# A change to a kernel

A Trainium2 kernel in Tile for eight cores. Each change is traced through the code before it is run; then its result is given, and at the end why.

## The inputs

From the reference program:

~~~python
kernel_name = 'mk_pixart_seq_d1_seqx_r4_af85eb'
~~~

The reference program's inputs, by name, type and shape, before any split over the cores:

~~~text
x: bfloat16 [4, 512, 256]
cond_1024: bfloat16 [4, 256]
ctx_1024: bfloat16 [4, 1601, 256]
L0_xcond_w_ada: bfloat16 [256, 2304]
L0_xcond_b_ada: bfloat16 [2304]
L0_xcond_w_qkv: bfloat16 [256, 768]
L0_xcond_b_qkv: bfloat16 [768]
L0_xcond_w_so: bfloat16 [256, 256]
L0_xcond_b_so: bfloat16 [256]
L0_xcond_w_q: bfloat16 [256, 256]
L0_xcond_b_q: bfloat16 [256]
L0_xcond_w_kv: bfloat16 [256, 512]
L0_xcond_b_kv: bfloat16 [512]
L0_xcond_w_co: bfloat16 [256, 256]
L0_xcond_b_co: bfloat16 [256]
L0_xcond_w_m1: bfloat16 [256, 2048]
L0_xcond_b_m1: bfloat16 [2048]
L0_xcond_w_m2: bfloat16 [1024, 256]
L0_xcond_b_m2: bfloat16 [256]
~~~

## The kernel

This version passes the check below. Parts that the changes do not touch are left out, as marked.

~~~python
from concourse import bass, mybir
from concourse.masks import make_identity
A = mybir.AluOpType
AF = mybir.ActivationFunctionType
ET = mybir.EngineType
F = mybir.dt.float32
B = mybir.dt.bfloat16
H = mybir.dt.float16
X = mybir.AxisListType.X
C = 256
HID = 1024
LC = 1601
NKT = 13
EPS = 1e-6
CSZ = [100] * 15 + [101]
SPL = [(0, 400), (400, 400), (800, 400), (1200, 401)]
MSC = 256.0
def input_shard_spec():
    bb = ("core_a", "core_b")
    return {
        "x": (bb, None, None),
        "cond_1024": (bb, None),
        "ctx_1024": (bb, None, None),
    }
def kernel(tc, ins, outs):
# ... lines 26 to 30 left out
    W = {k[len("L0_xcond_"):]: v for k, v in ins.items() if k.startswith("L0_xcond_")}
    with tc.sbuf_pool(name="const", bufs=1) as cp, \
# ... lines 33 to 36 left out
        def sbank(dt=F, n=512):
            return psS.tile([128, n if dt == F else 2 * n], dt, name="sb_", tag="S")
# ... lines 39 to 42 left out
        xt = cp.tile([128, 2, C], B, name="xt")
        condc = cp.tile([128, 2], B, name="condc")
        wada = cp.tile([128, 2, 9 * C], B, name="wada")
        wada_v = W["w_ada"][:, :].rearrange("(k p) n -> p k n", p=128)
        brow = cp.tile([96, 128], B, name="brow")
        nc.gpsimd.memset(brow[:], 0.0)
        rows = {}
        def brl(eng, key, ap, r0, n):
            eng.dma_start(out=brow[r0:r0 + n, :], in_=ap.rearrange("(r p) -> r p", p=128))
            rows[key] = r0
        def wload(name, eng, kk):
            n = W[name].shape[1]
            t = cp.tile([128, kk, n], B, name=name)
            eng.dma_start(out=t[:], in_=W[name][:, :].rearrange("(k p) n -> p k n", p=128))
            return t
        rv = lambda ap: ap.rearrange("(o n) -> o n", o=1)
        rowv = cp.tile([1, 9 * C], B, name="rowv")
# ... lines 60 to 67 left out
        ctxs = cp.tile([128, NKT, C], B, name="ctxs")
# ... lines 69 to 85 left out
        wco = wload("w_co", nc.sync, 2)
# ... lines 87 to 90 left out
        bm1r = cp.tile([128, 128], B, name="bm1r")
# ... lines 92 to 94 left out
        wm2 = wload("w_m2", nc.sync, 8)
        padv = lambda t: t[0:1].rearrange("o a (j e) -> o (a j) e", e=32)
        rowh = rowv[0:1, 7 * C:9 * C].rearrange("o (w h d) -> o w h d", w=2, d=16)
        mhalf = cp.tile([128, 1], F, name="mhalf")
        nc.vector.memset(mhalf[:], -0.5)
        zt = cp.tile([128, 512], B, name="zt")
        nc.vector.memset(zt[:], 0.0)
        warm = cp.tile([128, 1], F, name="warm")
        nc.scalar.activation(out=warm[:], in_=mhalf[:], func=AF.Exp)
        ident = cp.tile([128, 128], B, name="ident")
        make_identity(nc, ident[:])
        wsq, wsk, wqp, wkp = [cp.tile([128, 2, 16, 32], B, name=nm) for nm in ("wsq", "wsk", "wqp", "wkp")]
        for t in (wsq, wsk, wkp, wqp):
            nc.vector.memset(t[:], 0.0)
        onesr = cp.tile([128, 128], B, name="onesr")
        nc.vector.memset(onesr[:], 1.0)
        onesb = cp.tile([8, 128], B, name="onesb")
        nc.vector.memset(onesb[:], 0.0)
        nc.vector.memset(onesb[:].rearrange("a (j e) -> a j e", e=32)[:, :, 16:19], 1.0)
        sqrow, skrow, cqrow = [cp.tile([128, 4, 128], B, name=nm) for nm in ("sqrow", "skrow", "cqrow")]
# ... lines 115 to 117 left out
        t3s = cp.tile([128, 16, 32], H, name="t3s")
        nc.vector.memset(t3s[:], 0.0)
        svs = []
        for i in range(2):
            sv = cp.tile([128, 16, 17], B, name=f"sv{i}")
            nc.vector.memset(sv[:, :, 16:17], 1.0)
            svs.append(sv)
        cqz = [cp.tile([128, 4, 4, 128], B, name=f"cqz{i}") for i in range(2)]
        kT = cp.tile([128, 4, NKT * 128], B, name="kT")
        Vc = cp.tile([128, NKT, 16, 17], B, name="Vc")
        nident = cp.tile([128, 128], B, name="nident")
        t3b = [cp.tile([128, 4, 32], B, name=f"t3_{i}") for i in range(2)]
        qz = [[cp.tile([128, 128], B, name=f"qz{j}{e}") for e in range(2)] for j in range(4)]
        nc.vector.memset(cqz[0][:], 0.0)
        nc.vector.memset(kT[:, :, LC:], 0.0)
        identh = cp.tile([128, 128], H, name="identh")
        ind = cp.tile([128, 16, 128], B, name="ind")
        nc.vector.tensor_copy(out=identh[:], in_=ident[:])
        def const_pool():
            nc.gpsimd.memset(Vc[:, :, :, 16:17], 1.0)
            nc.gpsimd.tensor_scalar(out=nident[:], in0=ident[:], scalar1=-1.0, scalar2=0.0, op0=A.mult, op1=A.add)
            nc.gpsimd.memset(cqrow[:], 0.0)
            nc.gpsimd.memset(bz[:], 0.0)
            for t in t3b:
                nc.gpsimd.memset(t[:], 0.0)
            for j in range(4):
                for t in qz[j]:
                    nc.gpsimd.memset(t[:], 0.0)
        def padw(t, src, scale, eng):
            eng.tensor_scalar(out=t[:, :, :, 0:16], in0=src.rearrange("p k (h d) -> p k h d", d=16),
                              scalar1=scale, scalar2=0.0, op0=A.mult, op1=A.add)
        bcol = cp.tile([128, 96], F, name="bcol")
        bcolb = cp.tile([128, 96], B, name="bcolb")
        ce = cp.tile([128, 2], F, name="ce")
        csil = cp.tile([128, 2], B, name="csil")
        csb = cp.tile([128, 2, 128], B, name="csb")
        mc = cp.tile([128, 18], F, name="mc")
        def bias_cols(lo, hi):
            def f():
                bT = sbank(B)
                nc.tensor.transpose(bT[:, lo:hi], brow[lo:hi, :], ident[lo:hi, lo:hi])
                nc.vector.tensor_copy(out=bcol[:, lo:hi], in_=bT[:, lo:hi])
                nc.vector.tensor_copy(out=bcolb[:, lo:hi], in_=bT[:, lo:hi])
            return f
        def dummy(n):
            po = psO.tile([128, 512], F, name="pw", tag="O")
            for _ in range(n):
                nc.tensor.matmul(po[:], lhsT=zt[:, 0:128], rhs=zt[:], start=True, stop=True)
        def bias_ones():
            oT_ = sbank(B)
            nc.tensor.transpose(oT_[:, 0:8], onesb[:], ident[0:8, 0:8])
            r = rows["ck"]
            nc.vector.tensor_tensor(out=bcol[:, r:r + 4], in0=bcol[:, r:r + 4], in1=oT_[:, 0:4], op=A.add)
        def cond_silu():
            nc.scalar.activation(out=ce[:], in_=condc[:], func=AF.Exp, scale=-1.0)
            nc.vector.tensor_scalar(out=ce[:], in0=ce[:], scalar1=1.0, scalar2=None, op0=A.add)
            nc.vector.reciprocal(out=ce[:], in_=ce[:])
            nc.vector.tensor_tensor(out=csil[:], in0=ce[:], in1=condc[:], op=A.mult)
            nc.gpsimd.tensor_copy(out=csb[:], in_=csil[:].unsqueeze(2).to_broadcast([128, 2, 128]))
        def ada_cols(lo, hi):
            pm = sbank()
            for c in range(lo, hi):
                for k in range(2):
                    nc.tensor.matmul(pm[:, c:c + 1], lhsT=wada[:, k, c * 128:(c + 1) * 128],
                                     rhs=csil[:, k:k + 1], start=(k == 0), stop=(k == 1))
            nc.vector.tensor_tensor(out=mc[:, lo:hi], in0=pm[:, lo:hi], in1=bcol[:, lo:hi], op=A.add)
            nc.vector.tensor_scalar(out=mc[:, lo + 2:hi], in0=mc[:, lo + 2:hi], scalar1=1.0, scalar2=None, op0=A.add)
        gB = cp.tile([128, 3, C], B, name="gB")
        browg = cp.tile([1, 3, C], B, name="browg")
        wsog = cp.tile([128, 2, C], B, name="wsog")
        wcog = cp.tile([128, 2, C], B, name="wcog")
        wm2g = cp.tile([128, 8, C], B, name="wm2g")
        bz = cp.tile([128, C], B, name="bz")
        def gate_stages(gi, src, t, kk, key):
            o = 3 * gi + 2
            st = {}
            def a():
                pg = sbank()
                for k in range(2):
                    nc.tensor.matmul(pg[:, 0:C], lhsT=csb[:, k, :], rhs=wada[:, k, o * C:(o + 1) * C],
                                     start=(k == 0), stop=False)
                nc.tensor.matmul(pg[:, 0:C], lhsT=onesr[0:1, :], rhs=rowv[0:1, (3 + gi) * C:(4 + gi) * C], start=False, stop=True)
                nc.scalar.copy(out=gB[:, gi, :], in_=pg[:, 0:C])
            def mul(k):
                def f():
                    nc.gpsimd.tensor_tensor(out=t[:, k:k + 2, :], in0=src[:, k:k + 2, :],
                                            in1=gB[:, gi:gi + 1, :].to_broadcast([128, 2, C]), op=A.mult)
                return f
            def b():
                nc.gpsimd.tensor_tensor(out=browg[0:1, gi, :] if gi < 2 else bz[0:1, :], in0=rowv[0:1, gi * C:(gi + 1) * C],
                                        in1=gB[0:1, gi, :], op=A.mult)
            def c():
                pr = sbank()
                for k in range(2):
                    nc.tensor.matmul(pr[0:1, 0:C], lhsT=bcolb[:, rows[key] + k:rows[key] + k + 1], rhs=t[:, k, :],
                                     start=(k == 0), stop=(k == 1))
                nc.vector.tensor_tensor(out=browg[0:1, gi, :], in0=browg[0:1, gi, :], in1=pr[0:1, 0:C], op=A.add)
            return [a] + [mul(k) for k in range(0, kk, 2)] + [b] + ([c] if key is not None else [])
        def ln_stages(src, i, ci, hT, fast=False):
            st = {}
            def a():
                s6 = wp.tile([128, 6], F, name="st")
                mv = wp.tile([128, 2], F, name="mv")
                rs = wp.tile([128, 1], F, name="rs")
                nc.vector.bn_stats(out=s6[:], in_=src[:, i, :])
                nc.vector.bn_aggr(out=mv[:], in_=s6[:])
                if fast:
                    nc.vector.tensor_scalar(out=rs[:], in0=mv[:, 1:2], scalar1=EPS, scalar2=None, op0=A.add)
                else:
                    nc.gpsimd.tensor_scalar(out=rs[:], in0=mv[:, 1:2], scalar1=EPS, scalar2=1.0, op0=A.add, op1=A.mult)
                nc.gpsimd.tensor_tensor(out=rs[:], in0=rs[:], in1=mhalf[:], op=A.pow)
                st["mv"], st["rs"] = mv, rs
            def b():
                xn = wp.tile([128, C], H, name="xn")
                nc.vector.tensor_scalar(out=xn[:], in0=src[:, i, :], scalar1=st["mv"][:, 0:1], scalar2=st["rs"][:],
                                        op0=A.subtract, op1=A.mult)
                st["xn"] = xn
            def c():
                pts = [sbank(H), sbank(H)] if i == 0 else [sbank(H)] * 2
                for k in range(2):
                    nc.tensor.transpose(pts[k][:, k * 128:(k + 1) * 128], st["xn"][:, k * 128:(k + 1) * 128], identh[:])
                def post():
                    for k in range(2):
                        i_ = pts[k][:, k * 128:(k + 1) * 128]
                        if not fast and (k == 0 or i == 1):
                            nc.scalar.activation(out=hT[:, k, :], in_=i_, func=AF.Identity,
                                                 scale=mc[:, ci + 2 + k:ci + 3 + k], bias=mc[:, ci + k:ci + k + 1])
                        else:
                            nc.vector.tensor_scalar(out=hT[:, k, :], in0=i_, scalar1=mc[:, ci + 2 + k:ci + 3 + k],
                                                    scalar2=mc[:, ci + k:ci + k + 1], op0=A.mult, op1=A.add)
                return post
            return [a, b, c]
        def out_stages(get_po, i, wg, gi, src, dst):
            st = {}
            def a():
                ri = wp.tile([128, 16], F, name="ri")
                on = wp.tile([128, 16, 16], B, name="on")
                pov = get_po()[:, 0:272].rearrange("p (h e) -> p h e", e=17)
                nc.vector.reciprocal(out=ri[:], in_=pov[:, :, 16])
                nc.vector.tensor_tensor(out=on[:], in0=pov[:, :, 0:16], in1=ri[:].unsqueeze(2).to_broadcast([128, 16, 16]),
                                        op=A.mult)
                st["on"] = on
            def b():
                onf = st["on"][:].rearrange("p h d -> p (h d)")
                pt = sbank(B)
                for k in range(2):
                    nc.tensor.transpose(pt[:, k * 128:(k + 1) * 128], onf[:, k * 128:(k + 1) * 128], ident[:])
                def post():
                    oT = wp.tile([128, 256], B, name="oT")
                    nc.scalar.copy(out=oT[:], in_=pt[:, 0:256])
                    st["oT"] = oT
                return post
            def c():
                px = sbank()
                for k in range(2):
                    nc.tensor.matmul(px[:, 0:C], lhsT=st["oT"][:, k * 128:(k + 1) * 128], rhs=wg()[:, k, :],
                                     start=(k == 0), stop=False)
                nc.tensor.matmul(px[:, 0:C], lhsT=onesr[0:1, :], rhs=browg[0:1, gi, :], start=False, stop=True)
                return lambda: nc.vector.tensor_tensor(out=dst[:, i, :], in0=px[:, 0:C], in1=src[:, i, :], op=A.add)
            return [a, b, c]
        x1 = cp.tile([128, 2, C], F, name="x1")
        x2 = cp.tile([128, 2, C], F, name="x2")
        x3 = [cp.tile([128, C], B, name=f"x3_{i}") for i in range(2)]
        hT2 = [cp.tile([128, 2, 128], H, name=f"hT2_{i}") for i in range(2)]
        def proj(wt, hT, pq, a, last=True):
            for k in range(2):
                nc.tensor.matmul(pq, lhsT=wt[:, k, 4 * a:4 * a + 4, :].rearrange("p j e -> p (j e)"), rhs=hT[:, k, :],
                                 start=(k == 0), stop=(k == 1 and last))
        def front_stages(i):
            hT1 = cp.tile([128, 2, 128], H, name=f"hT1_{i}")
            sq = cp.tile([128, 4, 128], H, name=f"sq{i}")
            sk = cp.tile([128, 4, 128], H, name=f"sk{i}")
            mx = cp.tile([128, 4, 4], F, name=f"mx{i}")
            Ps = cp.tile([128, 4, 4, 128], B, name=f"Ps{i}")
            st = {}
            L = ln_stages(xt, i, 0, hT1)
            def mk_proj(wt, row, dst, eng):
                def f():
                    pq = sbank()
                    for a in range(4):
                        proj(wt, hT1, pq[:, a * 128:(a + 1) * 128], a, last=False)
                        nc.tensor.matmul(pq[:, a * 128:(a + 1) * 128], lhsT=row[:, a, :], rhs=onesr[:], start=False, stop=True)
                    return lambda: eng(out=dst[:].rearrange("p a q -> p (a q)"), in_=pq[:])
                return f
            L.append(mk_proj(wsq, sqrow, sq, nc.scalar.copy))
            L.append(mk_proj(wsk, skrow, sk, nc.vector.tensor_copy if i == 0 else nc.scalar.copy))
            def fv():
                pv = sbank()
                for k in range(2):
                    nc.tensor.matmul(pv[:, 0:C], lhsT=hT1[:, k, :], rhs=wqkv[:, k, 2 * C:3 * C], start=(k == 0), stop=(k == 1))
                return lambda: nc.scalar.copy(out=svs[i][:, :, 0:16], in_=pv[:, 0:C].rearrange("p (h d) -> p h d", d=16))
            def mk_s(j):
                def f():
                    ps = sbank()
                    for a in range(4):
                        nc.tensor.matmul(ps[:, a * 128:(a + 1) * 128], lhsT=sq[32 * j:32 * j + 16, a, :],
                                         rhs=sk[32 * j:32 * j + 16, a, :], start=True, stop=True, tile_position=(32 * j, 0))
                    return lambda: nc.vector.tensor_reduce(out=mx[:, :, j], in_=ps[:].rearrange("p (a k) -> p a k", a=4), axis=X, op=A.max)
                return f
            L += [mk_s(0), mk_s(1), mk_s(2), mk_s(3), fv]
            sqa = cp.tile([128, 4, 128], H, name=f"sqa{i}")
            def ft():
                nc.vector.tensor_scalar(out=t3s[:, :, 16], in0=mx[:].rearrange("p a j -> p (a j)"), scalar1=-1.0 / MSC,
                                        scalar2=None, op0=A.mult)
            def fqa():
                pq2 = [sbank() for _ in range(2 - i)]
                for e in range(2):
                    for aa in range(2):
# ... lines 326 to 330 left out
                        nc.tensor.matmul(o_, lhsT=t3s[:, 4 * a:4 * a + 4, :].rearrange("p j e -> p (j e)"),
                                         rhs=identh[:], start=False, stop=True)
                def post():
                    sqf = sqa[:].rearrange("p a q -> p (a q)")
                    if i == 1:
                        nc.scalar.copy(out=sqf, in_=pq2[0][:])
                    else:
                        nc.scalar.copy(out=sqf[:, 0:256], in_=pq2[0][:, 0:256])
                        nc.vector.tensor_copy(out=sqf[:, 256:512], in_=pq2[1][:, 0:256])
                return post
            def mk_st(j):
                def f():
                    ps = sbank()
                    for a in range(4):
                        nc.tensor.matmul(ps[:, a * 128:(a + 1) * 128], lhsT=sk[32 * j:32 * j + 17, a, :],
                                         rhs=sqa[32 * j:32 * j + 17, a, :], start=True, stop=True, tile_position=(32 * j, 0))
                    return lambda: nc.scalar.activation(out=Ps[:, j, :, :].rearrange("p a q -> p (a q)"), in_=ps[:], func=AF.Exp)
                return f
            L += [ft, fqa] + [mk_st(j) for j in range(4)]
            def fpv():
                po = sbank()
                for hh in range(16):
                    nc.tensor.matmul(po[:, hh * 17:hh * 17 + 17], lhsT=Ps[:, hh % 4, hh // 4, :], rhs=svs[i][:, hh, :],
                                     start=True, stop=True)
                st["po"] = po
            L.append(fpv)
            L += out_stages(lambda: st["po"], i, lambda: wsog, 0, xt, x1)
            L += ln_stages(x1, i, 6, hT2[i])
            def mk_fcq(e):
                def f():
                    pq = sbank()
                    for aa in range(2):
                        a = 2 * e + aa
                        o_ = pq[:, aa * 128:(aa + 1) * 128]
                        proj(wqp, hT2[i], o_, a, last=False)
                        nc.tensor.matmul(o_, lhsT=cqrow[:, a, :], rhs=onesr[:], start=False, stop=True)
                    def post():
                        for j in range(4):
                            o_ = cqz[i][32 * j:32 * j + 32, j, 2 * e:2 * e + 2, :].rearrange("p a q -> p (a q)")
                            (nc.scalar.copy if e == 0 or i == 1 else nc.vector.tensor_copy)(out=o_, in_=pq[32 * j:32 * j + 32, 0:256])
                    return post
                return f
            L += [mk_fcq(0), mk_fcq(1)]
            return L
        def run(f):
            p = f()
            if callable(p):
                p()
        po_x = [None, None]
        hT3s = [cp.tile([128, 2, 128], H, name=f"hT3_{i}") for i in range(2)]
        gTs = [cp.tile([128, 8, 128], B, name=f"gT{i}") for i in range(2)]
        def back_stages(i):
            hT3, gT = hT3s[i], gTs[i]
            L = out_stages(lambda: po_x[i], i, lambda: wcog, 1, x1, x2)
            L += ln_stages(x2, i, 12, hT3, i == 1)
            st = {}
            def bias(half, q4, t, o):
                g = 8 * half + 4 * q4
                nc.tensor.matmul(t[:, o:o + 512], lhsT=bm1r[:], rhs=ind[:, g:g + 4, :].rearrange("p c q -> p (c q)"), start=True,
                                 stop=False, skip_group_check=True)
            def mm(half, q4, t, o):
                for k in range(2):
                    for cc in range(4):
                        c = 8 * half + 4 * q4 + cc
                        nc.tensor.matmul(t[:, o + cc * 128:o + (cc + 1) * 128], lhsT=wm1[:, k, c * 128:(c + 1) * 128], rhs=hT3[:, k, :],
                                         start=False, stop=(k == 1), skip_group_check=True)
            def silu(q4, t, o):
                s_ = wp.tile([128, 512], B, name="sl_", bufs=4)
                st["s%d" % q4] = s_
                nc.scalar.activation(out=s_[:], in_=t[:, o:o + 512], func=AF.Silu)
            def mul(q4, t, o):
                nc.vector.tensor_tensor(out=gT[:, 4 * q4:4 * q4 + 4, :].rearrange("p c n -> p (c n)"), in0=st["s%d" % q4][:],
                                        in1=t[:, o:o + 512], op=A.mult)
            def mlp2(e, pz):
                if e == 0:
                    nc.tensor.matmul(pz[:, 0:C], lhsT=ind[:, 0, :], rhs=bz[:], start=True, stop=False)
                for c in range(4 * e, 4 * e + 4):
                    nc.tensor.matmul(pz[:, 0:C], lhsT=gT[:, c, :], rhs=wm2g[:, c, :], start=False, stop=(c == 7))
            def fin(pz, dst=None):
                nc.vector.tensor_tensor(out=(dst or x3[i])[:], in0=pz[:, 0:C], in1=x2[:, i, :], op=A.add)
            return L, dict(bias=bias, mm=mm, silu=silu, mul=mul, mlp2=mlp2, fin=fin)
        ctxT = cp.tile([128, 2, NKT * 128], B, name="ctxT")
        def ctx_t(g, eng):
            def f():
                pt = psY.tile([128, 2048], B, name="pt", tag="Y")
                pv = pt[:, 0:1024].rearrange("p (t k n) -> p t k n", t=4, k=2)
                tn = 4 if g < 3 else 1
                n = 128 if g < 3 else 65
                for t in range(tn):
                    for k in range(2):
                        nc.tensor.transpose(pv[:, t, k, 0:n], ctxs[0:n, 4 * g + t, k * 128:(k + 1) * 128], ident[0:n, 0:n])
                for k in range(2):
                    o_ = ctxT[:, k, 512 * g:512 * g + tn * 128].rearrange("p (t n) -> p t n", n=128)
                    eng(out=o_[:, :, 0:n], in_=pv[:, 0:tn, k, 0:n])
            return f
        def k_piece(a, chunks, big, dve=False):
            def f():
                r = rows["ck"] + a
                pk = psY.tile([128, 1024], F, name="pk", tag="Y") if big else sbank()
                s0 = chunks[0][0]
                for (c0, cn) in chunks:
                    for k in range(2):
                        nc.tensor.matmul(pk[:, c0 - s0:c0 - s0 + cn], lhsT=wkp[:, k, 4 * a:4 * a + 4, :].rearrange("p j e -> p (j e)"),
                                         rhs=ctxT[:, k, c0:c0 + cn], start=(k == 0), stop=(k == 1))
                n = chunks[-1][0] + chunks[-1][1] - s0
                if dve:
                    nc.vector.tensor_scalar(out=kT[:, a, s0:s0 + n], in0=pk[:, 0:n], scalar1=bcol[:, r:r + 1], scalar2=None, op0=A.add)
                else:
                    nc.scalar.activation(out=kT[:, a, s0:s0 + n], in_=pk[:, 0:n], func=AF.Identity, bias=bcol[:, r:r + 1])
            return f
        KCH = [(0, 512), (512, 512), (1024, 512), (1536, 65)]
        def v_piece(t, big, eng):
            def f():
                pv = psY.tile([128, 1024], F, name="pv", tag="Y") if big else sbank()
                tn = 2 if t < 12 else 1
                n = 128 if t < 12 else 65
                for e in range(tn):
                    for k in range(2):
                        nc.tensor.matmul(pv[0:n, e * C:(e + 1) * C], lhsT=ctxT[:, k, (t + e) * 128:(t + e) * 128 + n],
                                         rhs=wkv[:, k, C:2 * C], start=(k == 0), stop=(k == 1))
                eng(out=Vc[0:n, t:t + tn, :, 0:16], in_=pv[0:n, 0:tn * C].rearrange("p (t h d) -> p t h d", t=tn, d=16))
            return f
        vcp, acp = nc.vector.tensor_copy, nc.scalar.copy
        units = [(i, hh) for i in range(2) for hh in range(16)]
        nu = len(units)
        full = [cp.tile([128, 16, 16], B, name=f"full{i}") for i in range(2)]
        m12 = [cp.tile([128, 16, 16], F, name=f"m12_{i}") for i in range(2)]
        ust = [{} for _ in units]
        def a_start(n):
            ust[n]["cand"] = wp.tile([128, 128], F, name="cand", bufs=3)
            ust[n]["S"] = [None] * 4
        def a_mm(n, k):
            i, hh = units[n]
            s0, sn = SPL[k]
            ps = sbank()
            ust[n]["S"][k] = ps
            nc.tensor.matmul(ps[:, 0:sn], lhsT=cqz[i][:, hh % 4, hh // 4, :], rhs=kT[:, hh // 4, s0:s0 + sn], start=True, stop=True)
        def a_max(n, k, e0):
            ps = ust[n]["S"][k]
            o = CSZ[4 * k] * e0
            for e in range(e0, e0 + 2):
                gi = 4 * k + e
                nc.vector.max(out=ust[n]["cand"][:, gi * 8:gi * 8 + 8], in_=ps[:, o:o + CSZ[gi]])
                o += CSZ[gi]
        def a_tail(n, k):
            i, hh = units[n]
            s = ust[n]
            m = m12[i]
            if k == 0:
                nc.vector.max(out=m[:, hh, 0:8], in_=s["cand"][:])
            elif k == 1:
                s["cand2"] = wp.tile([128, 128], F, name="cand2", bufs=3)
                nc.vector.match_replace(out=s["cand2"][:], in_to_replace=m[:, hh, 0:8], in_values=s["cand"][:], imm_value=-3.0e38)
            elif k == 2:
                nc.vector.max(out=m[:, hh, 8:16], in_=s["cand2"][:])
                th = wp.tile([128, 4], F, name="th", bufs=3)
                t3 = t3b[n % 2][:, hh % 4, :]
                g = nc.gpsimd if n < nu - 1 else nc.vector
                t = m[:, hh, 15:16]
                g.tensor_scalar(out=th[:, 0:1], in0=m[:, hh, 0:1], scalar1=1e-6, scalar2=0.0, op0=A.mult, op1=A.add)
                g.tensor_scalar(out=th[:, 1:2], in0=t, scalar1=-2e-6, scalar2=th[:, 0:1], op0=A.mult, op1=A.add)
                g.tensor_scalar(out=th[:, 2:3], in0=th[:, 1:2], scalar1=th[:, 0:1], scalar2=t, op0=A.max, op1=A.subtract)
                g.tensor_copy(out=t3[:, 16:17], in_=th[:, 2:3])
                g.tensor_tensor(out=th[:, 3:4], in0=th[:, 2:3], in1=t3[:, 16:17], op=A.subtract)
                g.tensor_copy(out=t3[:, 17:18], in_=th[:, 3:4])
                g.tensor_tensor(out=t3[:, 18:19], in0=th[:, 3:4], in1=t3[:, 17:18], op=A.subtract)
                g = nc.gpsimd
                g.tensor_scalar(out=full[i][:, hh, :], in0=s["cand"][:].rearrange("p (c e) -> p c e", e=8)[:, :, 7], scalar1=t,
                                scalar2=0.0, op0=A.is_ge, op1=A.add)
        zc = [cp.tile([128, 16], F, name=f"zc{i}") for i in range(2)]
        tz = [cp.tile([128, 16], F, name=f"tz{i}") for i in range(2)]
        okc = [cp.tile([128, 1], B, name=f"okc{i}") for i in range(2)]
        flag = cp.tile([1, 1], mybir.dt.int32, name="flag")
        def z_cand(i):
            st = {}
            def a():
                d_ = wp.tile([128, 16, 16], F, name="zd")
                st["d"] = d_
                nc.gpsimd.tensor_tensor(out=d_[:], in0=m12[i][:], in1=m12[i][:, :, 15:16].to_broadcast([128, 16, 16]), op=A.subtract)
            def b():
                nc.scalar.activation(out=st["d"][:], in_=st["d"][:], func=AF.Exp)
            def c():
                nc.vector.tensor_reduce(out=zc[i][:], in_=st["d"][:], axis=X, op=A.add)
                fl = wp.tile([128, 16], F, name="fl")
                nc.vector.tensor_reduce(out=fl[:], in_=full[i][:], axis=X, op=A.max)
                nc.gpsimd.tensor_scalar(out=fl[:], in0=fl[:], scalar1=-0.6, scalar2=0.6, op0=A.mult, op1=A.add)
                nc.gpsimd.tensor_scalar(out=tz[i][:], in0=zc[i][:], scalar1=0.004, scalar2=0.0, op0=A.mult, op1=A.add)
                nc.gpsimd.tensor_tensor(out=tz[i][:], in0=tz[i][:], in1=fl[:], op=A.add)
                nc.gpsimd.tensor_tensor(out=zc[i][:], in0=zc[i][:], in1=fl[:], op=A.add)
            return [a, b, c]
        def z_check(i):
            pov = po_x[i][:, 0:272].rearrange("p (h e) -> p h e", e=17)
            dz = wp.tile([128, 16], F, name="dz")
            nc.vector.tensor_tensor(out=dz[:], in0=pov[:, :, 16], in1=zc[i][:], op=A.subtract)
            nc.vector.scalar_tensor_tensor(out=dz[:], in0=dz[:], scalar=-1.0, in1=dz[:], op0=A.mult, op1=A.max)
            nc.vector.tensor_tensor(out=dz[:], in0=dz[:], in1=tz[i][:], op=A.is_le)
            with nc.allow_low_precision(reason="counts up to 16 are exact"):
                nc.vector.tensor_reduce(out=okc[i][:], in_=dz[:], axis=X, op=A.add)
        def make_qa(n):
            i, hh = units[n]
            a, j = hh // 4, hh % 4
            pa = sbank()
            nc.tensor.matmul(pa[:, 0:128], lhsT=ident[:], rhs=cqz[i][:, j, a, :], start=True, stop=False)
            nc.tensor.matmul(pa[:, 0:128], lhsT=t3b[n % 2][:].rearrange("p j e -> p (j e)"), rhs=ident[:], start=False, stop=True)
            ust[n]["pa"] = pa
        def evac_qa(n):
            i, hh = units[n]
            a, j = hh // 4, hh % 4
            nc.scalar.copy(out=qz[j][a % 2][32 * j:32 * j + 32, :], in_=ust[n]["pa"][32 * j:32 * j + 32, 0:128])
        HALF = [(0, 7), (7, 6)]
        def b_st(n, e, dve):
            i, hh = units[n]
            a, j = hh // 4, hh % 4
            t0, tn = HALF[e]
            py = psY.tile([128, 1024], F, name="py", tag="Y")
            ust[n]["py%d" % e] = py
            for t in range(tn):
                nc.tensor.matmul(py[:, t * 128:(t + 1) * 128], lhsT=kT[:, a, (t0 + t) * 128:(t0 + t + 1) * 128],
                                 rhs=qz[j][a % 2][:], start=(t % 4 == 0), stop=dve, skip_group_check=True)
        def b_w(n, e, dve):
            nn = HALF[e][1] * 128
            Wt = wp.tile([128, 1024], B, name="Wt", bufs=4)
            ust[n]["w%d" % e] = Wt
            py = ust[n]["py%d" % e]
            if dve:
                nc.scalar.activation(out=Wt[:, 0:nn], in_=py[:, 0:nn], func=AF.Exp)
            else:
                nc.scalar.activation(out=Wt[:, 0:nn], in_=py[:, 0:nn], func=AF.Relu, scale=-1.0e6)
        def b_add(n, e):
            nn = HALF[e][1] * 128
            py = ust[n]["py%d" % e]
            for c0 in range(0, nn, 512):
                cn = min(512, nn - c0)
                nc.tensor.matmul(py[:, c0:c0 + cn], lhsT=nident[:], rhs=ust[n]["w%d" % e][:, c0:c0 + cn], start=False, stop=True,
                                 skip_group_check=True)
        def b_e(n, e, dve):
            t0, tn = HALF[e]
            nn = tn * 128
            py = ust[n]["py%d" % e]
            if e == 0:
                ust[n]["P"] = wp.tile([128, NKT * 128], B, name="P", bufs=3)
            P = ust[n]["P"][:, t0 * 128:t0 * 128 + nn]
            if dve:
                nc.vector.scalar_tensor_tensor(out=P, in0=py[:, 0:nn], scalar=0.0, in1=ust[n]["w%d" % e][:, 0:nn],
                                               op0=A.is_ge, op1=A.mult)
            else:
                nc.scalar.activation(out=P, in_=py[:, 0:nn], func=AF.Exp)
        def b_pv(n, lo, hi):
            i, hh = units[n]
            if hh == 0 and lo == 0:
                po_x[i] = psO.tile([128, 512], F, name="po", tag="O")
            po = po_x[i]
            for t in range(lo, hi):
                m = 128 if t < 12 else 65
                nc.tensor.matmul(po[:, hh * 17:hh * 17 + 17], lhsT=ust[n]["P"][0:m, t * 128:(t + 1) * 128],
                                 rhs=Vc[0:m, t, hh, :], start=(t == 0), stop=(t == NKT - 1))
        if True:
# ... lines 588 to 601 left out
            def pads():
                nc.gpsimd.tensor_scalar(out=padv(cqrow)[:, :, 0:16], in0=rowv[0:1, 6 * C:7 * C].rearrange("o (h d) -> o h d", d=16),
                                        scalar1=0.25, scalar2=0.0, op0=A.mult, op1=A.add)
                padw(wqp, wq[:], 0.25, nc.gpsimd)
                nc.gpsimd.memset(cqz[1][:], 0.0)
# ... lines 607 to 609 left out
            def pe(k):
                def f():
                    held[k] = F1[k]()
                return f
            def po(k):
                return lambda: held.pop(k)()
            pro = {
                2: [d(4), F1[0]], 3: [bias_cols(32, 38)], 4: [d(3)], 5: [], 6: [], 7: [ctx_t(0, acp)],
                8: [ctx_t(1, acp)], 9: [ctx_t(2, acp), ctx_t(3, acp)], 10: [d(2)],
                11: [lambda: padw(wkp, wkv[:, :, 0:C], 1.0, nc.vector), bias_ones, pads, g0[0], F1[1], d(1)],
                12: [], 13: [k_piece(0, KCH[0:2], True, True), g0[1], g0[2], pe(2)], 14: [],
                15: [po(2), k_piece(0, KCH[2:4], True, True), g0[3]],
                16: [pe(3), po(3)], 17: [pe(4), po(4)], 18: [lambda: ada_cols(6, 10), d(1)],
                19: [v_piece(0, True, acp), pe(5), pe(6)], 20: [po(5), po(6), v_piece(2, True, acp)],
                21: [v_piece(4, True, acp), v_piece(6, True, acp)], 22: [pe(7), po(7), d(2)],
            }
            for k, f in enumerate(F0):
# ... lines 627 to 629 left out
                for g in pro.get(k, []):
                    g()
            kp = [k_piece(a, c, True) for a in (1, 2, 3) for c in (KCH[0:2], KCH[2:4])]
            fill = kp[0:2] + [v_piece(t, True, acp) for t in (8, 10, 12)] + kp[2:]
            front = F1[8:] + [bias_cols(64, 66)] + gate_stages(1, wco, wcog, 2, "cv") + [lambda: ada_cols(12, 16)]
            front += gate_stages(2, wm2, wm2g, 8, None)
            post = None
            LAG = 3
            tick = 0
            a_start(0)
            a_mm(0, 0)
            for n in range(nu):
                v = n - LAG
                hasv = 0 <= v < nu
                nv = v + 1
                hasn = 0 <= nv < nu
                for k in range(4):
                    if k == 1 and 0 <= n - 2 < nu:
                        make_qa(n - 2)
                    if hasv:
                        if k == 0:
                            b_st(v, 1, False)
                            b_w(v, 0, False)
                        elif k == 1:
                            b_add(v, 0)
                            b_w(v, 1, False)
                        elif k == 2:
                            b_add(v, 1)
                            b_e(v, 0, False)
                    if k == 1 and 0 <= n - 2 < nu:
                        evac_qa(n - 2)
                    if k == 3:
                        if hasn:
                            b_st(nv, 0, False)
                        if hasv:
                            b_e(v, 1, False)
                    if 0 <= v - 1 < nu:
                        if k == 1:
                            b_pv(v - 1, 0, 7)
                        elif k == 2:
                            b_pv(v - 1, 7, NKT)
                            if units[v - 1] == (0, 15):
                                bs0, mlp0 = back_stages(0)
                                front[0:0] = bs0[0:1] + [lambda: z_check(0)] + bs0[1:]
                    if n < nu:
                        if k < 3:
                            a_mm(n, k + 1)
                        elif n + 1 < nu:
                            a_start(n + 1)
                            a_mm(n + 1, 0)
                    tl = (n - 1) if k == 0 and 0 <= n - 1 < nu else None
                    if tl is not None:
                        a_tail(tl, 0)
                    if n < nu:
                        a_max(n, k, 0)
                    if tl is not None:
                        a_tail(tl, 1)
                    if n < nu:
                        a_max(n, k, 2)
                    if tl is not None:
                        a_tail(tl, 2)
                    if post is not None:
                        post()
                        post = None
                    if n == 17 and k == 1:
                        front[0:0] = z_cand(0)
                    if n == 14 and k == 1:
                        front[0:0] = [lambda: nc.gpsimd.tensor_copy(out=ind[:], in_=ident[:, 0:16].unsqueeze(2).to_broadcast([128, 16, 128]))]
                    if fill:
                        fill.pop(0)()
                    if front and (k in (2, 3) or n < 2):
                        post = front.pop(0)()
                        post = post if callable(post) else None
                    tick += 1
            assert not fill and not front
            L_ = nu - 1
            P3 = [(0, 4), (4, 4), (8, 4), (12, 1)]
            last = {}
            def l_st(e):
                i, hh = units[L_]
                a, j = hh // 4, hh % 4
                py = sbank()
                last[e] = py
                for t in range(P3[e][1]):
                    nc.tensor.matmul(py[:, t * 128:(t + 1) * 128], lhsT=kT[:, a, (P3[e][0] + t) * 128:(P3[e][0] + t + 1) * 128],
                                     rhs=qz[j][a % 2][:], start=(t == 0), stop=True, skip_group_check=True)
            def l_x(e):
                Wt = wp.tile([128, 512], B, name="Wl", bufs=4)
                last["w", e] = Wt
                nn = P3[e][1] * 128
                nc.scalar.activation(out=Wt[:, 0:nn], in_=last[e][:, 0:nn], func=AF.Exp)
            def l_m(e):
                if e == 0:
                    ust[L_]["P"] = wp.tile([128, NKT * 128], B, name="P", bufs=3)
                nn = P3[e][1] * 128
                nc.vector.scalar_tensor_tensor(out=ust[L_]["P"][:, P3[e][0] * 128:P3[e][0] * 128 + nn], in0=last[e][:, 0:nn], scalar=0.0,
                                               in1=last["w", e][:, 0:nn], op0=A.is_ge, op1=A.mult)
            def warmup(t, n):
                for _ in range(n):
                    nc.tensor.matmul(t[:, 0:512], lhsT=zt[:, 0:128], rhs=zt[:], start=True, stop=True, skip_group_check=True)
            zc1 = z_cand(1)
            a_tail(L_, 0)
            b_st(L_ - 2, 1, True)
            b_w(L_ - 2, 0, False)
            a_tail(L_, 1)
            make_qa(L_ - 1)
            b_add(L_ - 2, 0)
            a_tail(L_, 2)
            if post is not None:
                post()
            zc1[0]()
            b_w(L_ - 2, 1, True)
            b_pv(L_ - 3, 0, NKT)
            evac_qa(L_ - 1)
            b_e(L_ - 2, 0, False)
            b_st(L_ - 1, 0, True)
            make_qa(L_)
            b_e(L_ - 2, 1, True)
            zc1[1]()
            b_w(L_ - 1, 0, True)
            b_st(L_ - 1, 1, True)
            evac_qa(L_)
            b_w(L_ - 1, 1, False)
            zc1[2]()
            b_e(L_ - 1, 0, True)
            for e in range(3):
                l_st(e)
            b_add(L_ - 1, 1)
            b_pv(L_ - 2, 0, NKT)
            for e in range(3):
                l_x(e)
            m0 = mlp0
            u0 = psY.tile([128, 1024], F, name="pm", tag="Y")
            warmup(u0, 1)
# ... lines 764 to 767 left out
            l_x(3)
            b_e(L_ - 1, 1, False)
            l_m(1)
            l_m(2)
# ... lines 772 to 777 left out
            g0 = psY.tile([128, 1024], F, name="pm", tag="Y")
# ... lines 779 to 796 left out
            pz0 = psO.tile([128, 512], F, name="pz", tag="O")
# ... lines 798 to 801 left out
            ga = psY.tile([128, 1024], F, name="pm", tag="Y")
# ... lines 803 to 812 left out
            gb = psY.tile([128, 1024], F, name="pm", tag="Y")
# ... lines 814 to 825 left out
        with cmp.Else():
            Ss = cp.tile([128, LC], F, name="Ss")
            R1 = cp.tile([128, LC], F, name="R1")
            for i in range(2):
                for hh in range(16):
                    n = 16 * i + hh
                    for e in range(2):
                        py = psY.tile([128, 1024], F, name="py", tag="Y")
# ... lines 834 to 839 left out
                    mm8 = wp.tile([128, 16], F, name="mm8")
                    nm = wp.tile([128, 1], F, name="nm")
# ... lines 842 to 847 left out
                    Pq = wp.tile([128, NKT * 128], B, name="P", bufs=3)
                    nc.vector.scalar_tensor_tensor(out=Pq[:, 0:LC], in0=R1[:], scalar=-2.9e38, in1=Ss[:], op0=A.is_lt, op1=A.mult)
                    P = wp.tile([128, NKT * 128], B, name="P", bufs=3)
                    ust[n]["P"] = P
                    for t0 in range(0, NKT, 7):
                        pt = psY.tile([128, 2048], B, name="pt", tag="Y")
# ... lines 854 to 863 left out
                u = psY.tile([128, 1024], F, name="pm", tag="Y")
# ... lines 865 to 868 left out
                u = psY.tile([128, 1024], F, name="pm", tag="Y")
# ... lines 870 to 876 left out
                x3f = wp.tile([128, C], B, name="x3f")
                ml["fin"](pz, x3f)
                nc.gpsimd.tensor_copy(out=x3[i][:], in_=x3f[:])
        every = [cp.tile([128, 8, C], B, name=f"every{i}") for i in range(2)]
# ... lines 881 to 896 left out
~~~

## The check

Each version is built for the chip and then run in the instruction-level simulator with its race detector on. The run must end, and the outputs must be finite and agree with the reference within bounds. A version can fail by a data race, a semaphore race, a deadlock, NaN or inf, wrong values, a read of memory that it has not written, or a refusal by the build. The simulator fills memory that was never written with NaN and refuses most reads of bytes that still belong to an earlier tile. Tile gives a tile its slot at its first write; tiles of one tag take their slots in the order in which the code first writes them, while other ready work may be reordered; a deadlock over slots is found when the kernel is built. The race detector takes semaphore waits and drains, with what follows from them, as order. Queue order serves between TensorE's matmuls and transposes, except in the row-tile case below; on another engine it does not order a compute instruction's write after an earlier compute instruction's read, whatever the distance. It also counts as data races, when nothing orders them, two engines on one PSUM bank and 32-partition quadrant, reads included; two matmuls from different row tiles of one tiling mode into one bank and quadrant; and two Pool instructions in which different Q7 cores both read or both write the same 16 partitions, the cores being counted from each operand's start partition. A wait on an engine's compute instruction covers its earlier compute instructions. Most reads of SBUF or PSUM bytes last written under another tensor's name are refused, padding included.

## Change 1, to the kernel above

~~~diff
--- before.py
+++ after.py
@@ -126,7 +126,8 @@
         kT = cp.tile([128, 4, NKT * 128], B, name="kT")
         Vc = cp.tile([128, NKT, 16, 17], B, name="Vc")
         nident = cp.tile([128, 128], B, name="nident")
-        t3b = [cp.tile([128, 4, 32], B, name=f"t3_{i}") for i in range(2)]
+        NT3 = 12
+        t3b = [cp.tile([128, 4, 32], B, name=f"t3_{i}") for i in range(NT3)]
         qz = [[cp.tile([128, 128], B, name=f"qz{j}{e}") for e in range(2)] for j in range(4)]
         nc.vector.memset(cqz[0][:], 0.0)
         nc.vector.memset(kT[:, :, LC:], 0.0)
@@ -365,9 +366,15 @@
                         proj(wqp, hT2[i], o_, a, last=False)
                         nc.tensor.matmul(o_, lhsT=cqrow[:, a, :], rhs=onesr[:], start=False, stop=True)
                     def post():
-                        for j in range(4):
-                            o_ = cqz[i][32 * j:32 * j + 32, j, 2 * e:2 * e + 2, :].rearrange("p a q -> p (a q)")
-                            (nc.scalar.copy if e == 0 or i == 1 else nc.vector.tensor_copy)(out=o_, in_=pq[32 * j:32 * j + 32, 0:256])
+                        o_ = lambda j: cqz[i][32 * j:32 * j + 32, j, 2 * e:2 * e + 2, :].rearrange("p a q -> p (a q)")
+                        if i == 0 and e == 0:
+                            for j in range(4):
+                                nc.scalar.copy(out=o_(j), in_=pq[32 * j:32 * j + 32, 0:256])
+                        else:
+                            cs = wp.tile([128, 256], B, name="cqs")
+                            (nc.scalar.copy if i == 1 else nc.vector.tensor_copy)(out=cs[:], in_=pq[:, 0:256])
+                            for j in range(4):
+                                nc.gpsimd.tensor_copy(out=o_(j), in_=cs[32 * j:32 * j + 32, :])
                     return post
                 return f
             L += [mk_fcq(0), mk_fcq(1)]
@@ -484,7 +491,7 @@
             elif k == 2:
                 nc.vector.max(out=m[:, hh, 8:16], in_=s["cand2"][:])
                 th = wp.tile([128, 4], F, name="th", bufs=3)
-                t3 = t3b[n % 2][:, hh % 4, :]
+                t3 = t3b[n % NT3][:, hh % 4, :]
                 g = nc.gpsimd if n < nu - 1 else nc.vector
                 t = m[:, hh, 15:16]
                 g.tensor_scalar(out=th[:, 0:1], in0=m[:, hh, 0:1], scalar1=1e-6, scalar2=0.0, op0=A.mult, op1=A.add)
@@ -531,7 +538,7 @@
             a, j = hh // 4, hh % 4
             pa = sbank()
             nc.tensor.matmul(pa[:, 0:128], lhsT=ident[:], rhs=cqz[i][:, j, a, :], start=True, stop=False)
-            nc.tensor.matmul(pa[:, 0:128], lhsT=t3b[n % 2][:].rearrange("p j e -> p (j e)"), rhs=ident[:], start=False, stop=True)
+            nc.tensor.matmul(pa[:, 0:128], lhsT=t3b[n % NT3][:].rearrange("p j e -> p (j e)"), rhs=ident[:], start=False, stop=True)
             ust[n]["pa"] = pa
         def evac_qa(n):
             i, hh = units[n]
@@ -630,78 +637,93 @@
                 for g in pro.get(k, []):
                     g()
             kp = [k_piece(a, c, True) for a in (1, 2, 3) for c in (KCH[0:2], KCH[2:4])]
-            fill = kp[0:2] + [v_piece(t, True, acp) for t in (8, 10, 12)] + kp[2:]
-            front = F1[8:] + [bias_cols(64, 66)] + gate_stages(1, wco, wcog, 2, "cv") + [lambda: ada_cols(12, 16)]
-            front += gate_stages(2, wm2, wm2g, 8, None)
+            vp = [v_piece(t, True, acp) for t in (8, 10, 12)]
+            fill = [(1, kp[0], 1.0), (3, vp[0], 0.48), (5, kp[1], 0.62), (7, vp[1], 0.48), (9, vp[2], 0.26), (13, kp[2], 1.0),
+                    (17, kp[3], 0.62), (25, kp[4], 1.0), (33, kp[5], 0.62)]
+            cost = {9: 0.26, 11: 0.48, 12: 0.48, 13: 0.48, 14: 0.48, 15: 0.48, 18: 0.26, 22: 0.69, 23: 0.33, 24: 0.33}
+            front = [(2 + 3 * (k - 8), F1[k], cost.get(k, 0)) for k in range(8, 25)]
+            g1 = gate_stages(1, wco, wcog, 2, "cv")
+            mk_ind = lambda: nc.gpsimd.tensor_copy(out=ind[:], in_=ident[:, 0:16].unsqueeze(2).to_broadcast([128, 16, 128]))
+            late = [bias_cols(64, 66), g1[0]] + g1[1:] + [lambda: ada_cols(12, 16), mk_ind] + z_cand(0)
+            front += [(max(54, 70 * (k >= len(late) - 3)) + 2 * k, f, 0.3 if k in (1, len(late) - 2) else 0) for k, f in enumerate(late)]
+            g2 = gate_stages(2, wm2, wm2g, 8, None)
             post = None
-            LAG = 3
-            tick = 0
+            NB = 4 * nu
+            b = -4
+            act = 0.0
+            urgent = 0
+            def b_step(v, k, dve=(False, False)):
+                hasv, hasn = 0 <= v < nu, 0 <= v + 1 < nu
+                if k == 1 and hasn:
+                    make_qa(v + 1)
+                if hasv:
+                    if k == 0:
+                        b_st(v, 1, dve[1])
+                        b_w(v, 0, dve[0])
+                    elif k == 1:
+                        if not dve[0]:
+                            b_add(v, 0)
+                        b_w(v, 1, dve[1])
+                    elif k == 2:
+                        if not dve[1]:
+                            b_add(v, 1)
+                        b_e(v, 0, dve[0])
+                if k == 1 and hasn:
+                    evac_qa(v + 1)
+                if k == 3:
+                    if v + 1 < nu - 1:
+                        b_st(v + 1, 0, False)
+                    if hasv:
+                        b_e(v, 1, dve[1])
+                if v >= 1:
+                    if k == 1:
+                        b_pv(v - 1, 0, 7)
+                    elif k == 2:
+                        b_pv(v - 1, 7, NKT)
             a_start(0)
             a_mm(0, 0)
-            for n in range(nu):
-                v = n - LAG
-                hasv = 0 <= v < nu
-                nv = v + 1
-                hasn = 0 <= nv < nu
-                for k in range(4):
-                    if k == 1 and 0 <= n - 2 < nu:
-                        make_qa(n - 2)
-                    if hasv:
-                        if k == 0:
-                            b_st(v, 1, False)
-                            b_w(v, 0, False)
-                        elif k == 1:
-                            b_add(v, 0)
-                            b_w(v, 1, False)
-                        elif k == 2:
-                            b_add(v, 1)
-                            b_e(v, 0, False)
-                    if k == 1 and 0 <= n - 2 < nu:
-                        evac_qa(n - 2)
-                    if k == 3:
-                        if hasn:
-                            b_st(nv, 0, False)
-                        if hasv:
-                            b_e(v, 1, False)
-                    if 0 <= v - 1 < nu:
-                        if k == 1:
-                            b_pv(v - 1, 0, 7)
-                        elif k == 2:
-                            b_pv(v - 1, 7, NKT)
-                            if units[v - 1] == (0, 15):
-                                bs0, mlp0 = back_stages(0)
-                                front[0:0] = bs0[0:1] + [lambda: z_check(0)] + bs0[1:]
-                    if n < nu:
-                        if k < 3:
-                            a_mm(n, k + 1)
-                        elif n + 1 < nu:
-                            a_start(n + 1)
-                            a_mm(n + 1, 0)
-                    tl = (n - 1) if k == 0 and 0 <= n - 1 < nu else None
-                    if tl is not None:
-                        a_tail(tl, 0)
-                    if n < nu:
-                        a_max(n, k, 0)
-                    if tl is not None:
-                        a_tail(tl, 1)
-                    if n < nu:
-                        a_max(n, k, 2)
-                    if tl is not None:
-                        a_tail(tl, 2)
-                    if post is not None:
-                        post()
-                        post = None
-                    if n == 17 and k == 1:
-                        front[0:0] = z_cand(0)
-                    if n == 14 and k == 1:
-                        front[0:0] = [lambda: nc.gpsimd.tensor_copy(out=ind[:], in_=ident[:, 0:16].unsqueeze(2).to_broadcast([128, 16, 128]))]
-                    if fill:
-                        fill.pop(0)()
-                    if front and (k in (2, 3) or n < 2):
-                        post = front.pop(0)()
-                        post = post if callable(post) else None
-                    tick += 1
-            assert not fill and not front
+            for s in range(4 * nu):
+                n, k = s // 4, s % 4
+                act = max(act - 0.86, -0.3)
+                if b <= s - 12 and act <= 0.35:
+                    v, kk = b // 4, b % 4
+                    assert not (v >= 1 and kk == 1 and any(f[1] in vp for f in fill))
+                    if not (v >= 1 and units[v - 1] == (1, 0) and kk == 1 and urgent > 0):
+                        b_step(v, kk)
+                        b += 1
+                        act += (0.8, 0.85, 0.8, 0.7)[kk] if v >= 0 else 0.16 * (kk == 1)
+                        if kk == 2 and v >= 1 and units[v - 1] == (0, 15):
+                            bs0, mlp0 = back_stages(0)
+                            front[0:0] = [(0, bs0[0], 0), (0, lambda: z_check(0), 0)]
+                            front += [(s + 4 + 2 * e, f, (0, 0.26, 0, 0, 0, 0.6)[e]) for e, f in enumerate(bs0) if e]
+                            front += [(s + 18 + 2 * e, f, 0) for e, f in enumerate(g2)]
+                            urgent = 2
+                if k < 3:
+                    a_mm(n, k + 1)
+                elif n + 1 < nu:
+                    a_start(n + 1)
+                    a_mm(n + 1, 0)
+                tl = (n - 1) if k == 0 and n > 0 else None
+                if tl is not None:
+                    a_tail(tl, 0)
+                a_max(n, k, 0)
+                if tl is not None:
+                    a_tail(tl, 1)
+                a_max(n, k, 2)
+                if tl is not None:
+                    a_tail(tl, 2)
+                if post is not None:
+                    post()
+                    post = None
+                if fill and s >= fill[0][0]:
+                    act += fill[0][2]
+                    fill.pop(0)[1]()
+                elif front and s >= front[0][0]:
+                    act += front[0][2]
+                    urgent -= 1
+                    post = front.pop(0)[1]()
+                    post = post if callable(post) else None
+            assert not fill and not front, (len(fill), len(front), b)
             L_ = nu - 1
             P3 = [(0, 4), (4, 4), (8, 4), (12, 1)]
             last = {}
@@ -728,26 +750,24 @@
                 for _ in range(n):
                     nc.tensor.matmul(t[:, 0:512], lhsT=zt[:, 0:128], rhs=zt[:], start=True, stop=True, skip_group_check=True)
             zc1 = z_cand(1)
-            a_tail(L_, 0)
-            b_st(L_ - 2, 1, True)
-            b_w(L_ - 2, 0, False)
-            a_tail(L_, 1)
-            make_qa(L_ - 1)
-            b_add(L_ - 2, 0)
-            a_tail(L_, 2)
+            BOTH = (True, True)
             if post is not None:
                 post()
+            b_step(b // 4, b % 4)
+            b += 1
+            for e in range(3):
+                a_tail(L_, e)
             zc1[0]()
-            b_w(L_ - 2, 1, True)
-            b_pv(L_ - 3, 0, NKT)
-            evac_qa(L_ - 1)
-            b_e(L_ - 2, 0, False)
-            b_st(L_ - 1, 0, True)
-            make_qa(L_)
-            b_e(L_ - 2, 1, True)
+            while b % 4:
+                b_step(b // 4, b % 4)
+                b += 1
+            for v in range(b // 4, L_ - 1):
+                for k in range(4):
+                    b_step(v, k, BOTH)
             zc1[1]()
             b_w(L_ - 1, 0, True)
             b_st(L_ - 1, 1, True)
+            make_qa(L_)
             evac_qa(L_)
             b_w(L_ - 1, 1, False)
             zc1[2]()
~~~

### Trace

1. Hunks in order.
 - `t3b` grows from 2 to `NT3 = 12` tiles of 256 B.
 - The `mk_fcq` post, except for i=0 e=0, goes through a new `wp` tile `cqs` and four Pool copies into `cqz[i]`.
 - `a_tail` and `make_qa` index `t3b[n % NT3]`.
 - The main loop becomes a list of timed `fill` and `front` entries, with a counter `b` throttled by `act`; `make_qa`, `b_st` and `b_pv` move into `b_step`. `z_cand(0)`, `mk_ind` and the stages of `g1` become `late` entries.
 - The tail uses `b_step(v, k, BOTH)`.

2. Does the 12-slot ring mix columns? Slot n % 12 always gets column hh % 4 = n % 4, since 4 divides 12 and 16. `const_pool` zeroes every tile with `for t in t3b`. `a_tail(n,2)` runs at s=4n+4 and `make_qa(n)` at b=4n-3, which needs s >= 4n+9. Overwrite by n+12 comes at s=4n+52. A lag below 55 is enough; step 6 gives 18 through s=84.

3. Are the `cqs` operands legal and written? `cs` gets all of `pq[:, 0:256]` from ACT or DVE, and Pool reads SBUF only. Output and input are both 32 x 256 bf16. `F1[24]` is due at s=50 and its post runs at 51; `a_mm(16,0)` comes at s=63. The bytes are written first. Growth is 2560 B plus 512 B per buffer, which is small.

4. Do the Pool copies collide between Q7 cores? A copy starting at partition 32 puts core 0 on 32-47, while a 128-partition Pool instruction uses core 2 there. The Trainium skill's GPSIMD page says consecutive Pool instructions are not a barrier between Q7 cores. The next `a_tail` instruction, `g.tensor_scalar(out=th[:, 0:1], ...)`, waits for a DVE `max` that does not depend on these copies. By the check's wording this is a possible race, depending on what waits Tile emits. It stays open.

5. Are the keys and values ready? `kp[0]`, `kp[1]` (a=1) run at s=1, 5 and are needed at s=15; `kp[2]`, `kp[3]` at 13, 17, needed at 31; `kp[4]`, `kp[5]` at 25, 33, needed at 47. The `vp` pieces run at 3, 7, 9; the first `b_pv` is b=5 at s >= 17. This closes.

6. When does `b` reach the step that inserts `z_check`? The test `kk == 2 and v >= 1 and units[v - 1] == (0, 15)` means v=16, b=66. Running `act = max(act - 0.86, -0.3)` with gate `act <= 0.35`:
 - s=8 to 11: b=-4 to -1. s=12: b=0, act 0.5. s=13: b=1, then `kp[2]` makes 1.55.
 - s=14: 0.69, skip, then F1[12] makes 1.17. s=15: 0.31, b=2. s=16, 17: b=3, 4, then `kp[3]` makes 1.51.
 - s=18: 0.65, skip, F1[13] to 1.13. s=19, 20: b=5, 6, to 1.54. s=21: 0.68, skip.
 - s=22 to 25: b=7 to 10, `kp[4]` makes 1.91. s=26: 1.05, skip. s=27 to 33: b=11 to 17, ending 1.41.
 - s=34: 0.55, skip. s=35 to 47: b=18 to 30, with F1[22] and F1[23] leaving 1.29. s=48: 0.43, skip. s=49: b=31.
 - From there 0.33 at s=50 and 0.3 at s=56 leave the act at -0.03 and -0.06 on the next trip, so no more skips.
 Six skips give b = s - 18, so b=66 falls at s=84. No skipped or accepted value is within 0.03 of the gate.

7. When is `z_cand(0)` due? `late` holds `bias_cols`, `g1[0]`, `g1[1:]`, `ada_cols`, `mk_ind` and three `z_cand` stages. `gate_stages(1, wco, wcog, 2, "cv")` returns a, one mul, b, c: four entries. The length is 1+4+1+1+3 = 10, and the last three are k=7, 8, 9. With `max(54, 70 * (k >= len(late) - 3)) + 2 * k` they are due at s=84, 86, 88.

8. Which comes first at s=84? The `b_step` block is ahead of `elif front and s >= front[0][0]` in the same trip. It executes `front[0:0] = [(0, bs0[0], 0), (0, lambda: z_check(0), 0)]`, which places both in front of the waiting `z_cand` entries. So s=84 pops `bs0[0]`, s=85 pops `z_check(0)`, and only s=86 pops the first `z_cand(0)` stage. `fill` is empty since s=33 and cannot delay this.

9. Does anything else write `zc[0]` before s=85? `z_check` reads `in1=zc[i][:]` in a subtract and `in1=tz[i][:]` in `is_le`. The printed writers are stage c of `z_cand`: `tensor_reduce(out=zc[i][:], ...)` and the Pool lines on `tz[i]` and `zc[i]`. No memset of either is printed. The old loop put `z_cand(0)` at the head at n=17, k=1, well before (0,15) finished its P times V product. Here the read is emitted before the first write, so Tile can give it no producer to wait for: `zc[0]` and `tz[0]` are unwritten.

10. Do the remaining places matter? `po_x[1]` is held back by `urgent`, set to 2 at s=84 and brought to 0 by `bs0[0]` and `z_check`. In the tail, `b_st(v + 1, 0, False)` followed by `b_w(..., True)` just omits `b_add`; the `stop` flag changes no data, the skill's PSUM page giving `last_mm` no effect.

11. Weighing. The Pool copies of step 4 are a possible race. The read in steps 8 and 9 is fixed by Python order and holds on every schedule: `z_check(0)` comes ahead of all of `z_cand(0)`. A read of never-written `zc[0]` and `tz[0]` is forecast, met at the build or at that instruction; NaN would only be its consequence.

Verdict before the run: it reads memory that it has not written, or goes out of bounds (chance of passing: 6 in 100).

### Result

The version deadlocked.

~~~text
concourse.bass_interp.DeadlockException: Deadlock detected!
Tile pk_922 (needed by I-923, InstMatmult from kernel.py::440) is waiting for a slot of tag 'Y' of pool 'psY' (bufs=2); all of that tag's slots are held by py_847, py_879.
If the tiles on a line above must be live at the same time, raise bufs= for their tag or give some of them another tag.
Core 0, ins I-924, InstMatmult from kernel.py::440 deadlocked waiting for instruction I-923, InstMatmult from kernel.py::440 to start in instruction I-924
Core 0, ins I-925, InstMatmult from kernel.py::440 deadlocked waiting for instruction I-924, InstMatmult from kernel.py::440 to start in instruction I-925
Core 0, ins I-927, InstActivation from kernel.py::446 deadlocked waiting for instruction I-924, InstMatmult from kernel.py::440 to complete in instruction I-927
Core 0, ins I-927, InstActivation from kernel.py::446 deadlocked waiting for instruction I-926, InstMatmult from kernel.py::440 to complete in instruction I-927
Core 0, ins I-929, InstMatmult from kernel.py::474 deadlocked waiting for instruction I-926, InstMatmult from kernel.py::440 to start in instruction I-929
Core 0, ins I-935, InstMatmult from kernel.py::346 deadlocked waiting for instruction I-929, InstMatmult from kernel.py::474 to start in instruction I-935
Core 0, ins I-936, InstMatmult from kernel.py::346 deadlocked waiting for instruction I-929, InstMatmult from kernel.py::474 to start in instruction I-936
Core 0, ins I-936, InstMatmult from kernel.py::346 deadlocked waiting for instruction I-935, InstMatmult from concourse/kernel
~~~

## Trying a fix

The message: pk_922, a k_piece tile, finds both Y slots held by py_847 and py_879; it ends cut. b_st(v, 1) takes the second slot at kk=0, and only b_e(v, 0) at kk=2 frees one, after a b_add queued behind the pk matmuls. By step 6's counts kp[2] at s=13 follows b=1, very likely pk_922; kp[3] at s=17 follows b=4, kp[5] at s=33 follows b=17. The timed fill set this off; the old one ended before b_st(0, 0). Fill has to wait until b % 4 is 0 or 3, where one slot is free. Later due times alone would depend on every act cost. Two more faults are mended: z_cand(0) after z_check(0) (steps 7 to 9), and step 4's Pool copies from partition 32 * j, replaced by whole-height multiplies with a block mask.

~~~diff
--- before.py
+++ after.py
@@ -135,4 +135,6 @@
         ind = cp.tile([128, 16, 128], B, name="ind")
         nc.vector.tensor_copy(out=identh[:], in_=ident[:])
+        jmask = cp.tile([128, 4], F, name="jmask")
+        nc.vector.tensor_reduce(out=jmask[:], in_=ident[:].rearrange("p (j e) -> p j e", e=32), axis=X, op=A.add)
         def const_pool():
             nc.gpsimd.memset(Vc[:, :, :, 16:17], 1.0)
@@ -375,5 +377,6 @@
                             (nc.scalar.copy if i == 1 else nc.vector.tensor_copy)(out=cs[:], in_=pq[:, 0:256])
                             for j in range(4):
-                                nc.gpsimd.tensor_copy(out=o_(j), in_=cs[32 * j:32 * j + 32, :])
+                                nc.gpsimd.tensor_scalar(out=cqz[i][:, j, 2 * e:2 * e + 2, :].rearrange("p a q -> p (a q)"), in0=cs[:],
+                                                        scalar1=jmask[:, j:j + 1], scalar2=0.0, op0=A.mult, op1=A.add)
                     return post
                 return f
@@ -646,5 +649,5 @@
             mk_ind = lambda: nc.gpsimd.tensor_copy(out=ind[:], in_=ident[:, 0:16].unsqueeze(2).to_broadcast([128, 16, 128]))
             late = [bias_cols(64, 66), g1[0]] + g1[1:] + [lambda: ada_cols(12, 16), mk_ind] + z_cand(0)
-            front += [(max(54, 70 * (k >= len(late) - 3)) + 2 * k, f, 0.3 if k in (1, len(late) - 2) else 0) for k, f in enumerate(late)]
+            front += [(54 + 2 * k, f, 0.3 if k in (1, len(late) - 2) else 0) for k, f in enumerate(late)]
             g2 = gate_stages(2, wm2, wm2g, 8, None)
             post = None
@@ -716,5 +719,5 @@
                     post()
                     post = None
-                if fill and s >= fill[0][0]:
+                if fill and s >= fill[0][0] and (b < 0 or b % 4 in (0, 3)):
                     act += fill[0][2]
                     fill.pop(0)[1]()
~~~

Recounted, kp[2] runs at s=14, kp[3] at 20, kp[4] at 25 and kp[5] at 34, before their readers at s=31 and 47, each with one Y slot free. z_cand(0) runs at s=68, 70 and 72, after a_tail(15, 2) at 64 and before b=66 at s=84. The mask adds 32 bytes a partition with padding and writes zeros over zeros. Left-out lines, S slots and Pool ordering remain the risk; passing looks somewhat more likely than not. Chance of passing: 66 in 100.

The patched version passed the check.

The pass confirms that the three repairs together satisfy the check; the patched version was not run on a chip. The fill condition cures the slot cycle and gives up only some earlier pops. The `z_cand` and `jmask` hunks were not tested alone. "Two more faults" overstates step 4, which stayed open: no run flagged those copies. "after a b_add queued behind the pk matmuls" is false for `kp[2]`: `b_add(0, 0)` is emitted in step b=1, before it.

## Why change 1 failed

The deciding rule is the check's slot rule, with first writes of a tag in code order: a new tile may wait only for a last reader that does not itself stand behind the new tile's work.

For `kp[2]` at s=13 the missing reader is `b_e(0, 0)`, emitted at s=15. Its `b_add` is already out, so it is not TensorE that holds it: it likely stands behind the piece's own evacuation on ScalarE, though the printed part of the message does not name it. For `kp[3]`, popped after kk=0, `b_add(1, 0)` is still to come as well.

Before the change, one `fill` entry was popped per trip and the list was empty after s=8, ahead of the first `py` at s=11.

On a chip. The build stops while the instructions are being ordered, so no program exists and nothing reaches a chip.

The trace in hindsight. Step 5 is right about readiness, but it asked too little. It took each `fill` entry for data readiness only ("This closes") and assumed that a 'Y' slot would be there; no step counted the tag. Step 6 even held the deciding state: "s=13: b=1, then `kp[2]`". Listing the live `py` tiles at that point would have shown two.

Steps 7 to 9 recount correctly: `z_check(0)` at s=85 precedes `z_cand(0)`. That fault was never run, because the build stops first; step 11 ranked it first without checking slots. The patched version does not have it, since `z_cand(0)` is due at s=68, 70 and 72 there. The patched version replaces the copies of step 4's possible race, so its pass does not settle that point.

To carry over. When a change moves tile-allocating work into a loop that keeps tiles of the same tag live across steps, count at each insertion point the tiles whose last reader is not yet emitted against `bufs`. Where they fill it, ask whether the reader that frees a slot would stand behind the new tile's own work. Readiness of the data does not answer that question.
